# A change to a kernel

A Trainium2 kernel in raw Bass. Each change is traced through the code before it is run; then its result is given, and at the end why.

## The inputs

The reference program's inputs, by name, type and shape:

~~~text
x: float32 [8, 512, 2048]
itok_B_3_7: int32 [8]
L0_cond_weight: float32 [8, 2048, 2048]
L0_ffn_W_res: float32 [16, 2048]
L0_ffn_W_pre: float32 [4, 2048]
L0_ffn_W_post: float32 [4, 2048]
L0_ffn_H_res_base: float32 [4, 4]
L0_ffn_H_pre_base: float32 [4]
L0_ffn_H_post_base: float32 [4]
L0_ffn_gate: float32 [1]
L0_ffn_W_branch: float32 [512, 512]
~~~

## The kernel

This version passes the check below. Parts that the changes do not touch are left out, as marked.

~~~python
from contextlib import ExitStack
import numpy as np
import concourse.bass as bass
from concourse import mybir
F32 = mybir.dt.float32
F32R = mybir.dt.float32r
I32 = mybir.dt.int32
ACT = mybir.ActivationFunctionType
ALU = mybir.AluOpType
AX = mybir.AxisListType.X
P = 128
BATCHES, TOKENS, DIM = 8, 512, 2048
ADAPTERS = 8
STREAMS = 4
C = DIM // STREAMS
TILES = TOKENS // P
CHUNKS = DIM // P
UNIT_CHUNKS = 2
PASS_UNITS = CHUNKS // UNIT_CHUNKS
UNITS = STREAMS * PASS_UNITS
LO_SLOTS = 4
HI_SLOTS = 4
AHEAD = 2
NRES = STREAMS * STREAMS
NLOGIT = NRES + 2 * STREAMS
GATE = NLOGIT
MIX_PAIRS = TILES * 2
OUT_SLOTS = 4
RMS_EPS = 1.1920929e-07
TAU = 0.1
# ... lines 31 to 44 stand in the diff
GATHER_AT = 5
X_AT = {28: (0,), 29: (1,), 30: (2,), 31: (3,), 32: (4,), 33: (5,), 34: (6, 7)}
RMS_AT = 0
# ... lines 48 to 71 left out
    for U, count in table.items():
# ... lines 73 to 78 left out
ASKS, DONES = 9, 10
GROUPS, GROUP = 4, P // 4
END_PLANES = TILES * GROUPS
ROWMAX, LOG, SUM, COLMAX, A, B, INV = range(7)
def build(nc, xt, xn, wt, ids, wall, base, wb, kept, out):
    ctx = ExitStack()
    with ctx:
# ... lines 86 to 89 left out
        def sem(name):
            return ctx.enter_context(nc.semaphore(name))
        def raw_and_low(name, shape):
            place = nc.sbuf_base
# ... lines 94 to 97 left out
        grouped = nc.alloc_sbuf_tensor_at("grouped", [P, GROUPS, TILES, C], F32,
# ... lines 99 to 103 left out
        cond = sb("cond", [P, 2, STREAMS, TILES, C])
        piece = sb("piece", [P, OUT_SLOTS, 2, C])
# ... lines 106 to 114 left out
        ident = sb("ident", [P, P])
        pair_sum = sb("pair_sum", [2 * NLOGIT, NLOGIT])
        base_sb = sb("base_sb", [P, NLOGIT + 1])
        logit = sb("logit", [P, TILES, NLOGIT])
# ... lines 119 to 128 left out
        late_own = nc.alloc_sbuf_tensor_at("late_own", [P, LATE_OWN, 2, C], F32,
# ... lines 130 to 133 left out
        spread_kern = nc.alloc_sbuf_tensor_at("spread_kern", [
            P, GROUPS, TILES * STREAMS, STREAMS], F32, offset=end_kern)
        own_kern = nc.alloc_sbuf_tensor_at("own_kern", [P, GROUPS, TILES * STREAMS], F32,
                                           offset=end_kern + GROUPS * TILES * NRES * 4)
        end_minus = end_kern + GROUPS * TILES * (NRES + STREAMS) * 4
        minus_ident = nc.alloc_sbuf_tensor_at("minus_ident", [P, P], F32R, offset=end_minus)
# ... lines 140 to 146 stand in the diff
            "p (t g m) -> p t g m", g=GROUPS, m=P)
# ... lines 148 to 153 stand in the diff
        assert len(late_out) == LATE_SLOTS
        assert CHUNKS == END_PLANES and LO_SLOTS == OUT_SLOTS == TILES == STREAMS
        acc = [ps(f"acc{t}", [P, C]) for t in range(TILES)]
# ... lines 157 to 163 stand in the diff
        base_in, wall_in, wb_in = sem("base_in"), sem("wall_in"), sem("wb_in")
        const_hi, const_ready = sem("const_hi"), sem("const_ready")
# ... lines 166 to 180 left out
        act_ask, act_done = sem("act_ask"), sem("act_done")
        gate_exp, gate_ready = sem("gate_exp"), sem("gate_ready")
# ... lines 183 to 189 stand in the diff
        cond_grouped = sem("cond_grouped")
        matrix_ready, kern_spread = sem("matrix_ready"), sem("kern_spread")
        mix_block_ready, block_mixed = sem("mix_block_ready"), sem("block_mixed")
        out_ready = sem("out_ready")
        late_turned, late_hi_ready = sem("late_turned"), sem("late_hi_ready")
        late_taken, late_lo_ready = sem("late_taken"), sem("late_lo_ready")
        late_post_ready = sem("late_post_ready")
# ... lines 197 to 203 stand in the diff
        mixed = sem("mixed")
        y_spread = sem("y_spread")
# ... lines 206 to 209 left out
        def wait_unit(eng, b, unit):
            n, u = divmod(unit, PASS_UNITS)
            if isinstance(b, int) and b * UNITS + unit < 0:
                return
            if u < PASS_UNITS - 1:
                eng.wait_ge(unit_done, (b * STREAMS + n) * (PASS_UNITS - 1) + u + 1)
            else:
                eng.wait_ge(acc_done, (b * STREAMS + n + 1) * TILES)
# ... lines 218 to 227 left out
        def _(sp):
            def index(value):
                return value if isinstance(value, int) else sp.snap(value)
            def adapter_of(b):
                return sp.value_load(ids[0:1, bass.ds(b, 1)], min_val=0, max_val=ADAPTERS - 1)
            def load_weights(adapter, b, unit):
                slot = unit % LO_SLOTS
                place = index(adapter * UNITS + unit % UNITS)
                wait_unit(sp, b, unit - LO_SLOTS)
                sp.dma_start(w_raw[:, slot, :, :],
                             wt[bass.ds(place, 1), :, :]
                             .rearrange("a p (k c) -> (a p) k c", k=UNIT_CHUNKS)
                             ).then_inc(w_in[slot], 16)
            def load_x(b, u):
                place = index(b * PASS_UNITS + u)
                wait_unit(sp, b - 1, 3 * PASS_UNITS + u)
                sp.dma_start(x_raw[:, 2 * u:2 * u + 2, :],
# ... lines 245 to 250 stand in the diff
                for g in range(GROUPS):
                    sp.dma_start(grouped[j * GROUP:(j + 1) * GROUP, g, :, :],
                                 cond[g * GROUP:(g + 1) * GROUP, 1, j, :, :]
# ... lines 254 to 274 stand in the diff
                last = isinstance(b, int) and b == BATCHES - 1
                if not end:
                    for k in range(UNIT_CHUNKS):
                        sp.dma_start(x_raw[:, k, :], xt[0, :, k * TOKENS:(k + 1) * TOKENS]
                                     ).then_inc((x_first_in, x_in[0])[k], 16)
                    adapter = adapter_of(b)
                    for k in range(UNIT_CHUNKS):
                        sp.dma_start(w_raw[:, 0, k, :],
                                     wt[bass.ds(index(adapter * UNITS), 1), :,
# ... lines 284 to 292 left out
                for U in range(UNITS):
# ... lines 294 to 296 left out
                    if not end and U == CONSTANTS_IN:
                        sp.dma_start(wall_raw, wall).then_inc(wall_in, 16)
                        sp.dma_start(wb_raw, wb).then_inc(wb_in, 16)
                        sp.dma_start(base_sb[:], base.to_broadcast([P, NLOGIT + 1])
                                     ).then_inc(base_in, 16)
                    if not last:
                        if unit == UNITS - 1:
                            following = adapter_of(b + 1)
                        if unit >= UNITS:
# ... lines 306 to 311 stand in the diff
                                     ).then_inc(late_kept, 16)
            batches(sp, body, ending)
            for slot in range(OUT_SLOTS):
                sp.wait_ge(stored[slot], (BATCHES - 1) * 2 * 16)
            for slot in range(LATE_SLOTS):
                sp.wait_ge(late_added[slot], len(range(slot, LATES * MIX_PAIRS, LATE_SLOTS)) * 16)
            sp.wait_ge(stored_last, (MIX_PAIRS + 1) * 16)
        @block.gpsimd
        def _(pool):
            nc.gpsimd.memset(ident[:], 0.0).then_inc(ident_zero, 1)
# ... lines 322 to 325 left out
            def add_residual(c, q):
                place, slot = c * MIX_PAIRS + q, q % OUT_SLOTS
                residual = xn[bass.ds(place, 1), :, :].rearrange("a p (s c) -> (a p) s c", s=2)
                pool.wait_ge(y_spread, (place + 1) * 2)
                nc.gpsimd.dma_start(piece[:, slot, :, :], residual, accum_op=ALU.add
                                    ).then_inc(residual_in[slot], 16)
            def store(c, q):
                pool.wait_ge(mixed, 1 + c * MIX_PAIRS + q + 1)
                nc.gpsimd.dma_start(out[bass.ds(c * MIX_PAIRS + q, 1), :, :]
# ... lines 335 to 337 left out
            def add_late(r):
                late, q = divmod(r, MIX_PAIRS)
                place, slot = (BATCHES - 2 - late) * MIX_PAIRS + q, r % LATE_SLOTS
                pool.wait_ge(late_spread, (r + 1) * 2)
                pool.wait_ge(stored[q % OUT_SLOTS], (place // OUT_SLOTS + 1) * 16)
                nc.gpsimd.dma_start(out[bass.ds(place, 1), :, :]
# ... lines 344 to 358 stand in the diff
                                    xn[(BATCHES - 1) * MIX_PAIRS + q, :, :]
                                    .rearrange("p (e c) -> p e c", e=2),
                                    accum_op=ALU.add).then_inc(end_added[q], 16)
            for b in range(1, BATCHES):
                spread_at = SPREAD_AT_LATE if b - 1 >= FIRST_LATE else SPREAD_AT
                for U in range(UNITS):
                    for q in range(MIX_PAIRS):
                        if b > 1 and stores_at(b - 2)[q] + 1 == U + UNITS:
                            store(b - 2, q)
                        if stores_at(b - 1)[q] + 1 == U:
                            store(b - 1, q)
# ... lines 370 to 394 stand in the diff
            def w_high(b, unit):
                act.wait_ge(w_in[unit % LO_SLOTS],
                            (b * (UNITS // LO_SLOTS) + unit // LO_SLOTS + 1) * 16)
                wait_unit(act, b, unit - HI_SLOTS)
                nc.scalar.activation(w_hi[:, unit % HI_SLOTS, :, :],
                                     w_raw[:, unit % LO_SLOTS, :, :], ACT.Copy
                                     ).then_inc(w_hi_ready, 1)
            def x_high(b, u):
                act.wait_ge(x_in[u], (b + 1) * 16)
# ... lines 404 to 406 left out
            def first_high():
                for k in range(UNIT_CHUNKS):
                    act.wait_ge((x_first_in, x_in[0])[k], 16)
# ... lines 410 to 414 left out
            def evacuate(b, parity, n, t):
# ... lines 416 to 419 left out
                if n == 0 and not (isinstance(b, int) and b < 2):
                    act.wait_ge(mixed, 1 + (b - 1) * MIX_PAIRS)
# ... lines 422 to 431 left out
            def ending():
                b, c = BATCHES, BATCHES - 1
                first_tile, job = FIRST_LATE * TILES, (BATCHES * STREAMS - 1) * TILES
                asks, dones = c * ASKS, c * DONES
                def weigh(o, i, weight, signal):
                    nc.scalar.activation(o, i, ACT.Copy, scale=weight).then_inc(signal, 1)
                def pre_high(t):
                    act.wait_ge(pre_turned, first_tile + t + 1)
                    if t > 0:
                        act.wait_ge(y_ready, first_tile + t)
                    else:
                        act.wait_ge(late_turned, TILES)
                    nc.scalar.activation(end_t[:, 0, :], y_ps[t % 2][:], ACT.Copy
                                         ).then_inc(pre_hi_ready, 1)
                def pre_low(t):
# ... lines 447 to 456 stand in the diff
                              logit[:, t, NRES + STREAMS + i:NRES + STREAMS + i + 1],
                              y_block_ready)
                def copy_y(t):
# ... lines 460 to 480 stand in the diff
                    act.wait_ge(late_post_ready, LATES)
                    for r in range(2 * k, 2 * k + 2):
                        slot = r % LATE_SLOTS
                        if r >= LATE_SLOTS:
# ... lines 485 to 497 stand in the diff
                for k in range(C // P):
                    act.wait_ge(turn_done, job + k + 1)
# ... lines 500 to 503 left out
                    nc.scalar.activation((cond_t, xpre_t)[k % 2][:, 0, :],
                                         (turn_ps, y_ps[0])[k % 2][:], ACT.Copy
                                         ).then_inc(cond_hi_ready, 1)
                    if k == 1:
                        act.wait_ge(cond_ready, job + TILES)
                        nc.scalar.activation(acc[TILES - 1][:], acc[TILES - 1][:], ACT.Square,
                                             accum_out=ssq[:, TILES - 1, STREAMS - 1:STREAMS]
                                             ).then_inc(acc_free, 1)
                        act.wait_ge(ident_ready, 1)
                        nc.scalar.activation(minus_ident[:], ident[:], ACT.Copy, scale=-1.0
# ... lines 514 to 558 stand in the diff
                    act.wait_ge(project_done, job)
                nc.scalar.activation(cond_t[:, 0, :], turn_ps[:], ACT.Copy
# ... lines 561 to 564 left out
            def copy_logits(b, place):
                act.wait_ge(project_done, b * STREAMS * TILES)
                nc.scalar.activation(place[0:2 * NLOGIT, :], logit_ps[0:2 * NLOGIT, :],
                                     ACT.Copy).then_inc(logit_copied, 1)
# ... lines 569 to 576 left out
            def answer_log_step(asks, k):
                ask = asks + (3 if k == 0 else 6)
                if k > 0:
                    answer(ask, vec[:, LOG, :], vec[:, SUM, :], ACT.Ln)
                    ask = ask + 1
                answer(ask, work[:], work[:], ACT.Exp)
                answer(ask + 1, vec[:, LOG, :], vec[:, SUM, :], ACT.Ln)
                answer(ask + 2, work[:], work[:], ACT.Exp)
            def spread_y(c, q):
                slot, (t, p) = q % OUT_SLOTS, divmod(q, 2)
                act.wait_ge(y_ready, c * TILES + t + 1)
                act.wait_ge(stored[slot], (c * MIX_PAIRS + q) // OUT_SLOTS * 16)
# ... lines 589 to 592 left out
            def spread_first_stream(c, side, q):
                slot, (t, p) = q % OUT_SLOTS, divmod(q, 2)
                act.wait_ge(matrix_made, c + 1)
                act.wait_ge(stored[slot], (c * MIX_PAIRS + q) // OUT_SLOTS * 16)
# ... lines 597 to 600 left out
            def body(b, parity, end):
                last = isinstance(b, int) and b == BATCHES - 1
# ... lines 603 to 608 left out
                asks, dones = (b - 1) * ASKS, (b - 1) * DONES
# ... lines 610 to 662 left out
        def _(dve):
# ... lines 664 to 670 left out
            def x_low(b, u):
                dve.wait_ge(x_hi_ready, b * PASS_UNITS + u + 1)
# ... lines 673 to 676 left out
            def constants():
# ... lines 678 to 689 left out
                nc.vector.tensor_reduce(same_stream[:], by_stream, AX, ALU.add
                                        ).then_inc(masks_ready, 1)
                nc.vector.tensor_reduce(same_token[:], ident[:].rearrange(
                    "p (j k) -> p k j", j=STREAMS), AX, ALU.add).then_inc(masks_ready, 1)
                nc.vector.tensor_copy(select[:], by_stream.unsqueeze(2).to_broadcast(
                    [P, GROUPS, STREAMS, GROUP])).then_inc(masks_ready, 1)
# ... lines 696 to 701 left out
                nc.vector.tensor_scalar(gate[:, 2:3], gate[:, 1:2], -1.0, 1.0, ALU.mult,
                                        ALU.add).then_inc(mixed, 1)
# ... lines 704 to 709 left out
            def body(b, parity, end, alone=False):
# ... lines 711 to 718 left out
                def after(number):
                    dve.wait_ge(step, number)
# ... lines 721 to 743 left out
                def mean_square():
                    dve.wait_ge(acc_free, b * STREAMS * TILES)
                    link(reduce(vec[:, 0, 0:TILES], ssq[:], AX, ALU.add))
                    nc.vector.tensor_scalar(vec[:, 0, 0:TILES], vec[:, 0, 0:TILES], 1.0 / DIM,
                                            RMS_EPS, ALU.mult, ALU.add).then_inc(act_ask, 1)
                    asked[1] += 2
                def statistics():
# ... lines 751 to 766 left out
                    tt(heads, heads, head_b, ALU.subtract).then_inc(act_ask, 1)
# ... lines 768 to 775 left out
                def log_step(k):
# ... lines 777 to 786 left out
                    tt(work_r, source, over_rows(ROWMAX), ALU.subtract).then_inc(act_ask, 1)
# ... lines 788 to 853 left out
                def pre_low(t):
                    dve.wait_ge(pre_hi_ready, c * TILES + t + 1)
                    nc.vector.tensor_tensor(xpre_t[:, 1, :], y_ps[t % 2][:],
                                            xpre_t[:, 0, :].bitcast(F32), ALU.subtract
                                            ).then_inc(pre_lo_ready, 1)
                def mix_term(c, side, q, j):
                    (t, p), slot = divmod(q, 2), q % OUT_SLOTS
                    first_term = 1 if c >= FIRST_LATE else 0
                    if j == first_term:
                        dve.wait_ge(residual_in[slot], (c * 2 + q // OUT_SLOTS + 1) * 16)
# ... lines 864 to 876 left out
                def share_ending():
                    for k in range(C // P):
                        job = (BATCHES * STREAMS - 1) * TILES + k
                        parts = (cond_t, xpre_t)[k % 2]
# ... lines 881 to 892 left out
                    dve.wait_ge(masks_ready, 3)
                    link(tt(spread_kern[:], logit_ps[:, 0:GROUPS * TILES * NRES].rearrange(
                        "p (g f j) -> p g f j", g=GROUPS, j=STREAMS),
                            same_stream[:].unsqueeze(1).unsqueeze(1).to_broadcast(
                                [P, GROUPS, TILES * STREAMS, STREAMS]), ALU.mult))
                    link(reduce(own_kern[:], spread_kern[:], AX, ALU.add))
                    def block_of(t):
                        weights = own_kern[:, :, t * STREAMS:(t + 1) * STREAMS]
                        tt(mix_block[:, t, :, :].rearrange("p g (i k) -> p g i k", i=STREAMS),
                           weights.unsqueeze(3).to_broadcast([P, GROUPS, STREAMS, GROUP]),
                           same_token[:].unsqueeze(1).unsqueeze(1).to_broadcast(
# ... lines 904 to 920 stand in the diff
                if first:
                    dve.wait_ge(first_hi_ready, UNIT_CHUNKS)
# ... lines 923 to 928 left out
                for U in range(UNITS):
                    n, u = divmod(U, PASS_UNITS)
# ... lines 931 to 983 left out
        def _(pe):
            def half_unit(b, U, half):
# ... lines 986 to 988 left out
                if n == 0 and not half:
                    pe.wait_ge(x_lo_ready, b * PASS_UNITS + u + 1)
                for t in range(half * TILES // 2, (half + 1) * TILES // 2):
# ... lines 992 to 1002 left out
                    if u == PASS_UNITS - 1:
                        mm.then_inc(acc_done, 1)
                if half and u < PASS_UNITS - 1:
                    mm.then_inc(unit_done, 1)
            def unit_by_product(u):
# ... lines 1008 to 1025 left out
                mm.then_inc(unit_done, 1)
            def turn(source, plane_job, k):
# ... lines 1028 to 1031 left out
                for t in range(TILES):
                    mm = nc.tensor.transpose(turn_ps[:, t * P:(t + 1) * P],
                                             source[:, t, k * P:(k + 1) * P], ident[:])
                mm.then_inc(turn_done, 1)
            def project(n, k, job, parts=cond_t):
                pe.wait_ge(cond_lo_ready, job + 1)
                chunk = n * (C // P) + k
                nc.tensor.matmul(logit_ps[0:2 * NLOGIT, :], wall_sb[:, chunk, :],
                                 parts[:, 0, :], start=(chunk == 0), stop=False,
                                 skip_group_check=True)
                mm = nc.tensor.matmul(logit_ps[0:NLOGIT, :], wall_sb[:, chunk, 0:NLOGIT],
                                      parts[:, 1, :], start=False, stop=(chunk == CHUNKS - 1),
                                      skip_group_check=True)
                mm.then_inc(project_done, 1)
            def gather(b, place):
                pe.wait_ge(logit_copied, b)
                for t in range(TILES):
                    mm = nc.tensor.matmul(turn_ps[:, t * NLOGIT:(t + 1) * NLOGIT],
                                          place[0:2 * NLOGIT, t * P:(t + 1) * P], pair_sum[:],
                                          start=True, stop=True)
                mm.then_inc(logit_gathered, 1)
            def turn_pre(c, t):
# ... lines 1054 to 1056 left out
                for k in range(C // P):
                    cols = slice(k * P, (k + 1) * P)
                    mm = nc.tensor.transpose(y_ps[t % 2][:, cols], xpre[:, 0, cols], ident[:])
                mm.then_inc(pre_turned, 1)
            def branch(c, t, bank):
                pe.wait_ge(pre_lo_ready, c * TILES + t + 1)
                for k in range(C // P):
                    cols = slice(k * P, (k + 1) * P)
                    high, low = xpre_t[:, 0, cols], xpre_t[:, 1, cols]
                    for m, (stationary, half) in enumerate(((high, 0), (high, 1), (low, 0))):
                        mm = nc.tensor.matmul(bank[:], stationary, wb_sb[:, half, k, :],
                                              start=(k == 0 and m == 0),
                                              stop=(k == C // P - 1 and m == 2))
                mm.then_inc(y_ready, 1)
            def ending():
                first_tile, job = FIRST_LATE * TILES, (BATCHES * STREAMS - 1) * TILES
                def turn_last(k):
# ... lines 1074 to 1079 left out
                    for t in range(TILES):
                        if k == 0 and t == TILES - 1:
                            pe.wait_ge(cond_ready, job + TILES)
                        mm = nc.tensor.transpose((turn_ps, y_ps[0])[k % 2][:, t * P:(t + 1) * P],
# ... lines 1084 to 1100 stand in the diff
                    pe.wait_ge(pre_hi_ready, first_tile + t + 1)
                    nc.tensor.matmul(y_ps[t % 2][:], minus_ident[:], end_t[:, 0, :],
                                     start=False, stop=True, skip_group_check=True
                                     ).then_inc(pre_taken, 1)
                def turn_late(k):
                    late, t = divmod(k, TILES)
                    if late == 0:
                        pe.wait_ge(pre_ready, (BATCHES - 2) * TILES + t + 1)
                    else:
                        pe.wait_ge(late_back, 16)
                    if k == 1:
                        pe.wait_ge(logit_copied, BATCHES)
                    if k == 2:
                        pe.wait_ge(stats_read, BATCHES)
                    if k > 2:
                        pe.wait_ge(late_lo_ready, k - 1)
                    for m in range(C // P):
                        cols = slice(m * P, (m + 1) * P)
                        mm = nc.tensor.matmul(late_turn[k][:, cols], (xpre, late_x)[late][:, t, cols],
                                              ident[:], start=(m == 0), stop=(m == C // P - 1),
                                              skip_group_check=True)
                    mm.then_inc(late_turned, 1)
                def take_late(k):
                    pe.wait_ge(minus_ready, 1)
                    pe.wait_ge(late_hi_ready, k + 1)
                    nc.tensor.matmul(late_turn[k][:], minus_ident[:], late_parts[k % 2][:, 0, :],
                                     start=False, stop=True, skip_group_check=True
                                     ).then_inc(late_taken, 1)
                def multiply(parts, bank):
                    for k in range(C // P):
                        cols = slice(k * P, (k + 1) * P)
                        high, low = parts[:, 0, cols], parts[:, 1, cols]
                        for m, (stationary, half) in enumerate(((high, 0), (high, 1), (low, 0))):
                            mm = nc.tensor.matmul(bank[:], stationary, wb_sb[:, half, k, :],
                                                  start=(k == 0 and m == 0),
                                                  stop=(k == C // P - 1 and m == 2))
                    return mm
                def branch_late(k):
# ... lines 1139 to 1160 stand in the diff
                    for g in range(GROUPS):
                        mm = nc.tensor.matmul(logit_ps[:, g * width:(g + 1) * width],
                                              select[:, g, :, :].rearrange("p j k -> p (j k)"),
# ... lines 1164 to 1178 stand in the diff
                        turn_last(k + 1)
                    project(STREAMS - 1, k, job + k, (cond_t, xpre_t)[k % 2])
                turn_late(0)
# ... lines 1182 to 1216 stand in the diff
                    U, half = divmod(H, 2)
                    n = U // PASS_UNITS
                    if end or U >= BY_PRODUCT:
                        half_unit(b, U, half)
                    elif half == 0:
                        unit_by_product(U)
                    if n > 0 or end:
                        job = (b * STREAMS + n - 1) * TILES
                        plane, side = (n - 1, parity) if n > 0 else (STREAMS - 1, 1 - parity)
                        at = H % (2 * PASS_UNITS)
# ... lines 1227 to 1245 left out
def kernel(x, itok_B_3_7, L0_cond_weight, L0_ffn_W_res, L0_ffn_W_pre, L0_ffn_W_post,
# ... lines 1247 to 1254 left out
    xn = x.reshape(BATCHES, TILES, P, 2, 2 * C).transpose(0, 1, 3, 2, 4)
    xn = xn.reshape(BATCHES, MIX_PAIRS, P, 2 * C).copy()
# ... lines 1257 to 1280 left out
    last = got[-1].reshape(TILES, 2, STREAMS, GROUP, 2, C).transpose(0, 1, 4, 3, 2, 5)
# ... lines 1282 to 1285 left out
~~~

## The check

Each version is built for the chip and then run in the instruction-level simulator with its race detector on. The run must end, and the outputs must be finite and agree with the reference within bounds. A version can fail by a data race, a semaphore race, a deadlock, NaN or inf, wrong values, a read of memory that it has not written, or a refusal by the build. The simulator fills memory that was never written with NaN and refuses most reads of bytes that still belong to an earlier tile.

## Change 1, to the kernel above

~~~diff
--- before.py
+++ after.py
@@ -31,14 +31,16 @@
 LATES = 2
 FIRST_LATE = BATCHES - 1 - LATES
 LATE_TILES = LATES * TILES
-LATE_OWN, LATE_SLOTS = 3, 5
+LATE_OWN, LATE_SLOTS = 3, 11
+COPIED = 10
+MIX_ORDER = tuple(range(COPIED, 16)) + tuple(range(COPIED))
+BLOCK_ORDER = (2, 3, 0, 1)
 BLOCKS = 2
 FAST = 24
 FIRST_X = 3
 CONSTANTS_IN, CONSTANTS_AT = 2, 6
 BY_PRODUCT = 2
 WARM_UP = 32
-SUMS_AFTER = 2
 TURN_AT = {True: (0, 1, 2, 3), False: (1, 5, 8, 11)}
 PROJECT_AT = {True: (1, 2, 3, 4), False: (4, 8, 11, 15)}
 SPLIT_AT = {True: (0, 0, 1, 1), False: (1, 3, 4, 6)}
@@ -140,7 +142,8 @@
         assert end_minus + P * 4 <= (
             w_hi_place + HI_SLOTS * UNIT_CHUNKS * C * 4)
         end_out = x_raw
-        end_c, end_term = cond[:, 1, :, :, :], cond[:, 0, :, :, :]
+        end_c = cond[:, 1, :, :, :]
+        pre_diag = cond[:, 0, 0, :, :].rearrange("p t (j m) -> p t j m", j=STREAMS)
         mix_block = w_raw[:, 0:2, :, :].rearrange("p s k c -> p (s k c)").rearrange(
             "p (t g m) -> p t g m", g=GROUPS, m=P)
         y_block = w_raw[:, 2:4, :, :].rearrange("p s k c -> p (s k c)").rearrange(
@@ -148,6 +151,8 @@
         y_sb = piece[:].rearrange("p s e c -> p (s e) c")
         late_out = [late_own[:, i, :, :] for i in range(LATE_OWN)]
         late_out += [piece[:, i, :, :] for i in range(OUT_SLOTS // 2, OUT_SLOTS)]
+        for j in range(1, STREAMS):
+            late_out += [cond[:, 0, j, 2 * h:2 * h + 2, :] for h in range(2)]
         end_t = nc.alloc_sbuf_tensor_at("end_t", [P, 2, C], F32R, offset=xpre_place)
         late_parts = (cond_t, xpre_t)
         late_x = w_raw[:, 0:2, :, :].rearrange("p s k c -> p (s k) c")
@@ -157,7 +162,8 @@
         logit_ps = ps("logit_ps", [P, C])
         turn_ps = ps("turn_ps", [P, C])
         y_ps = [ps(f"y_ps{i}", [P, C]) for i in range(2)]
-        end_bank = acc + y_ps
+        end_bank = (turn_ps, acc[3], acc[0], acc[1], acc[2], y_ps[0], y_ps[1], logit_ps)
+        sum_bank = acc[TILES - 1]
         late_turn = [y_ps[1]] + [(turn_ps, logit_ps)[k % 2] for k in range(1, LATE_TILES)]
         w_in = [sem(f"w_in{i}") for i in range(LO_SLOTS)]
         x_in = [sem(f"x_in{i}") for i in range(PASS_UNITS)]
@@ -183,7 +189,7 @@
         pre_ready, pre_turned = sem("pre_ready"), sem("pre_turned")
         pre_hi_ready, pre_lo_ready = sem("pre_hi_ready"), sem("pre_lo_ready")
         y_ready = sem("y_ready")
-        pre_weighed, pre_taken = sem("pre_weighed"), sem("pre_taken")
+        pre_spread, pre_taken = sem("pre_spread"), sem("pre_taken")
         minus_ready, masks_ready = sem("minus_ready"), sem("masks_ready")
         y_copied, y_block_ready = sem("y_copied"), sem("y_block_ready")
         base_summed, base_ready = sem("base_summed"), sem("base_ready")
@@ -197,7 +203,6 @@
         late_y_ready, late_spread = sem("late_y_ready"), sem("late_spread")
         late_added = [sem(f"late_added{i}") for i in range(LATE_SLOTS)]
         matrix_made = sem("matrix_made")
-        pre_summed = [sem(f"pre_summed{i}") for i in range(TILES)]
         late_kept, late_back = sem("late_kept"), sem("late_back")
         end_added = [sem(f"end_added{i}") for i in range(MIX_PAIRS)]
         step = sem("step")
@@ -245,6 +250,10 @@
                              xt[bass.ds(place, 1), :, :]
                              .rearrange("a p (k s) -> (a p) k s", k=UNIT_CHUNKS)
                              ).then_inc(x_in[u], 16)
+            def load_last_residual(q):
+                wait_unit(sp, BATCHES - 1, 3 * PASS_UNITS + q)
+                sp.dma_start(end_out[:, 2 * q:2 * q + 2, :], xn[(BATCHES - 1) * MIX_PAIRS + q, :, :]
+                             .rearrange("p (e c) -> p e c", e=2)).then_inc(x_in[q], 16)
             def group_cond(j):
                 if j == STREAMS - 1:
                     sp.wait_ge(cond_ready, BATCHES * STREAMS * TILES)
@@ -254,21 +263,22 @@
                                  ).then_inc(cond_grouped, 16)
             def store_planes(n, number):
                 q, e = divmod(n, 2)
-                sp.wait_ge(out_ready, n + number)
+                sp.wait_ge(out_ready, MIX_ORDER.index(n) + number)
                 sp.dma_start(out[(BATCHES - 1) * MIX_PAIRS + q, :, e * C:(e + number) * C]
                              .rearrange("p (e c) -> p e c", e=number),
                              end_out[:, n:n + number, :]).then_inc(stored_last, 16)
             def ending():
+                load_last_residual(MIX_PAIRS - 1)
                 sp.wait_ge(acc_done, BATCHES * STREAMS * TILES)
                 sp.wait_ge(late_kept, 16)
                 sp.dma_start(late_x, kept.rearrange("p (t c) -> p t c", t=TILES)
                              ).then_inc(late_back, 16)
                 for j in range(STREAMS):
                     group_cond(j)
-                for q in range(MIX_PAIRS - 1):
-                    store_planes(2 * q, 2)
-                for e in range(2):
-                    store_planes(END_PLANES - 2 + e, 1)
+                for n in MIX_ORDER[0:END_PLANES - 2:2]:
+                    store_planes(n, 2)
+                for n in MIX_ORDER[END_PLANES - 2:]:
+                    store_planes(n, 1)
             def rows(t, place):
                 return t[bass.ds(place, 1), :, :].rearrange("a p (s c) -> (a p) s c", s=2)
             def body(b, parity, end):
@@ -306,6 +316,8 @@
                             load_weights(following, b, unit)
                     if not last and U > 3 * PASS_UNITS:
                         load_x(b + 1, U - 3 * PASS_UNITS - 1)
+                    if last and U - 3 * PASS_UNITS - 1 in range(COPIED // 2, MIX_PAIRS):
+                        load_last_residual(U - 3 * PASS_UNITS - 1)
                     if last and U == 0:
                         sp.wait_ge(pre_ready, (FIRST_LATE + 1) * TILES)
                         sp.dma_start(kept.rearrange("p (t c) -> p t c", t=TILES), xpre[:]
@@ -344,15 +356,6 @@
                                     .rearrange("a p (s c) -> (a p) s c", s=2),
                                     late_out[slot], accum_op=ALU.add
                                     ).then_inc(late_added[slot], 16)
-            def sum_pre(t, j):
-                pool.wait_ge(pre_weighed, (t + 1) * STREAMS)
-                if j > 1:
-                    pool.wait_ge(pre_summed[t], (j - 1) * 16)
-                nc.gpsimd.dma_start(end_term[:, 0, t, :], end_term[:, j, t, :], accum_op=ALU.add
-                                    ).then_inc(pre_summed[t], 16)
-            def add_late_tile(k):
-                add_late(2 * k)
-                add_late(2 * k + 1)
             def add_end(q):
                 pool.wait_ge(base_ready, 2 * q + 2)
                 nc.gpsimd.dma_start(end_out[:, 2 * q:2 * q + 2, :],
@@ -370,25 +373,20 @@
                         if U == spread_at[q]:
                             add_residual(b - 1, q)
             store(BATCHES - 2, MIX_PAIRS - 1)
-            sum_pre(0, 1)
-            sum_pre(1, 1)
-            sum_pre(0, 2)
-            sum_pre(2, 1)
-            sum_pre(1, 2)
-            add_late_tile(0)
-            sum_pre(0, 3)
-            sum_pre(3, 1)
-            sum_pre(2, 2)
-            sum_pre(1, 3)
-            add_late_tile(1)
-            sum_pre(3, 2)
-            sum_pre(2, 3)
-            add_late_tile(2)
-            sum_pre(3, 3)
-            for k in range(3, LATE_TILES):
+            def add_late_tile(k):
+                add_late(2 * k)
+                add_late(2 * k + 1)
+            for k in range(4):
                 add_late_tile(k)
-            for q in range(MIX_PAIRS):
-                add_end(q)
+            add_end(0)
+            add_end(1)
+            add_late_tile(4)
+            add_end(2)
+            add_late_tile(5)
+            add_late_tile(6)
+            add_end(3)
+            add_end(4)
+            add_late_tile(7)
         @block.scalar
         def _(act):
             nc.scalar.preload_act_table_set("natural_log_exp_and_others")
@@ -447,10 +445,10 @@
                     act.wait_ge(pre_taken, t + 1)
                     nc.scalar.activation(end_t[:, 1, :], y_ps[t % 2][:], ACT.Copy
                                          ).then_inc(pre_lo_ready, 1)
-                def weigh_streams(t):
+                def spread_pre(t):
                     for j in range(STREAMS):
-                        weigh(end_term[:, j, t, :], end_c[:, j, t, :],
-                              logit[:, t, NRES + j:NRES + j + 1], pre_weighed)
+                        weigh(pre_diag[:, t, j, :], ident[:],
+                              logit[:, t, NRES + j:NRES + j + 1], pre_spread)
                 def spread_post(t):
                     for i in range(STREAMS):
                         weigh(y_block[:, t, :, i * GROUP:(i + 1) * GROUP], select[:, :, i, :],
@@ -460,21 +458,18 @@
                     act.wait_ge(y_ready, first_tile + t + 1)
                     nc.scalar.activation(y_sb[:, t, :], y_ps[t % 2][:], ACT.Copy
                                          ).then_inc(y_copied, 1)
-                def late_halves(k):
-                    parts = late_parts[k % 2]
+                def late_high(k):
                     act.wait_ge(late_turned, k + 1)
                     if k < 2:
                         act.wait_ge(project_done, job + C // P)
                     else:
                         act.wait_ge(late_y_ready, k - 1)
-                    nc.scalar.activation(parts[:, 0, :], late_turn[k][:], ACT.Copy
+                    nc.scalar.activation(late_parts[k % 2][:, 0, :], late_turn[k][:], ACT.Copy
                                          ).then_inc(late_hi_ready, 1)
+                def late_low(k):
                     act.wait_ge(late_taken, k + 1)
-                    nc.scalar.activation(parts[:, 1, :], late_turn[k][:], ACT.Copy
+                    nc.scalar.activation(late_parts[k % 2][:, 1, :], late_turn[k][:], ACT.Copy
                                          ).then_inc(late_lo_ready, 1)
-                def pre_halves(t):
-                    pre_high(t)
-                    pre_low(t)
                 def spread_late(k):
                     late, t = divmod(k, TILES)
                     act.wait_ge(late_y_ready, k + 1)
@@ -485,13 +480,13 @@
                             act.wait_ge(late_added[slot], r // LATE_SLOTS * 16)
                         for s in range(2):
                             i = 2 * (r % 2) + s
-                            nc.scalar.activation(late_out[slot][:, s, :], acc[k % TILES][:],
+                            nc.scalar.activation(late_out[slot][:, s, :], acc[k % 3][:],
                                                  ACT.Copy, scale=late_post[:, late, t, i:i + 1]
                                                  ).then_inc(late_spread, 1)
                 def copy_base(n):
                     act.wait_ge(base_summed, n + 1)
-                    nc.scalar.activation(end_out[:, n, :], end_bank[n % len(end_bank)][:],
-                                         ACT.Copy).then_inc(base_ready, 1)
+                    nc.scalar.activation(end_out[:, n, :], sum_bank[:], ACT.Copy
+                                         ).then_inc(base_ready, 1)
                 act.wait_ge(acc_done, job + TILES)
                 nc.scalar.activation(cond[:, 1, STREAMS - 1, TILES - 1, :], acc[TILES - 1][:],
                                      ACT.Copy).then_inc(cond_ready, 1)
@@ -514,45 +509,66 @@
                                              ).then_inc(minus_ready, 1)
                 answer_rms(asks, dones)
                 copy_logits(b, end_logit)
-                late_halves(0)
+                late_high(0)
+                late_low(0)
                 answer_softmaxes(asks)
+                late_high(1)
                 answer_log_step(asks, 0)
-                late_halves(1)
                 act.wait_ge(mixed, 1 + c * MIX_PAIRS)
-                weigh_streams(0)
-                late_halves(2)
-                weigh_streams(1)
-                late_halves(3)
-                weigh_streams(2)
+                spread_pre(0)
+                late_low(1)
+                spread_pre(1)
+                late_high(2)
+                spread_post(0)
+                spread_late(0)
+                pre_high(0)
+                spread_pre(2)
+                pre_low(0)
+                late_low(2)
+                late_high(3)
+                spread_late(1)
+                spread_post(1)
+                spread_pre(3)
                 for slot in range(OUT_SLOTS):
                     act.wait_ge(stored[slot], (BATCHES - 1) * 2 * 16)
-                spread_late(0)
-                late_halves(4)
-                weigh_streams(3)
-                spread_late(1)
-                late_halves(5)
+                copy_y(0)
+                pre_high(1)
+                spread_post(2)
+                spread_post(3)
+                pre_low(1)
+                late_low(3)
+                copy_base(0)
+                late_high(4)
                 spread_late(2)
-                late_halves(6)
+                copy_y(1)
+                copy_base(1)
                 spread_late(3)
-                pre_halves(0)
-                late_halves(7)
+                copy_base(2)
+                late_low(4)
+                pre_high(2)
+                answer_log_step(asks, 1)
+                copy_base(3)
+                pre_low(2)
+                copy_base(4)
                 spread_late(4)
-                answer_log_step(asks, 1)
-                copy_y(0)
-                pre_halves(1)
+                late_high(5)
+                late_high(6)
+                copy_y(2)
+                late_low(5)
+                copy_base(5)
+                late_low(6)
+                pre_high(3)
                 spread_late(5)
-                copy_y(1)
-                pre_halves(2)
+                copy_base(6)
                 spread_late(6)
-                copy_y(2)
-                pre_halves(3)
+                copy_base(7)
+                pre_low(3)
+                late_high(7)
+                copy_base(8)
+                copy_y(3)
+                late_low(7)
+                copy_base(9)
                 spread_late(7)
-                spread_post(0)
-                copy_y(3)
-                for t in range(1, TILES):
-                    spread_post(t)
-                for n in range(END_PLANES):
-                    copy_base(n)
             def split_turned(job):
                 act.wait_ge(turn_done, job + 1)
                 if not (isinstance(job, int) and job == 0):
@@ -904,17 +920,23 @@
                                [P, GROUPS, STREAMS, GROUP]), ALU.mult
                            ).then_inc(mix_block_ready, 1)
                     def add_base(n):
-                        dve.wait_ge(end_added[n // 2], 16)
-                        dve.wait_ge(block_mixed, n + 1)
-                        tt(end_out[:, n, :], end_bank[n % len(end_bank)][:], end_out[:, n, :],
+                        bank = end_bank[MIX_ORDER.index(n) % len(end_bank)]
+                        if n < COPIED:
+                            dve.wait_ge(end_added[n // 2], 16)
+                        else:
+                            dve.wait_ge(x_in[n // 2], (BATCHES + 1) * 16)
+                        dve.wait_ge(block_mixed, MIX_ORDER.index(n) + 1)
+                        tt(end_out[:, n, :], bank[:], end_out[:, n, :],
                            ALU.add).then_inc(out_ready, 1)
                     dve.wait_ge(late_turned, LATE_TILES)
-                    block_of(0)
-                    for t in range(TILES):
-                        if t + 1 < TILES:
-                            block_of(t + 1)
-                        for g in range(GROUPS):
-                            add_base(t * GROUPS + g)
+                    block_of(BLOCK_ORDER[0])
+                    block_of(BLOCK_ORDER[1])
+                    for place, n in enumerate(MIX_ORDER):
+                        if place == 2:
+                            block_of(BLOCK_ORDER[2])
+                        if place == 6:
+                            block_of(BLOCK_ORDER[3])
+                        add_base(n)
                 if alone:
                     share_ending()
                     return
@@ -1084,17 +1106,19 @@
                                                  end_c[:, STREAMS - 1, t, k * P:(k + 1) * P],
                                                  ident[:])
                     mm.then_inc(turn_done, 1)
-                def turn_last_pre(t):
-                    pe.wait_ge(pre_summed[t], (STREAMS - 1) * 16)
+                def weigh_and_turn(t):
+                    pe.wait_ge(pre_spread, (t + 1) * STREAMS)
                     if t == 1:
                         pe.wait_ge(late_lo_ready, 1)
                     if t > 1:
                         pe.wait_ge(y_copied, t - 1)
                     for k in range(C // P):
                         cols = slice(k * P, (k + 1) * P)
-                        mm = nc.tensor.matmul(y_ps[t % 2][:, cols], end_term[:, 0, t, cols],
-                                              ident[:], start=(k == 0), stop=(k == C // P - 1),
-                                              skip_group_check=True)
+                        for j in range(STREAMS):
+                            mm = nc.tensor.matmul(y_ps[t % 2][:, cols], end_c[:, j, t, cols],
+                                                  pre_diag[:, t, j, :], start=(k == 0 and j == 0),
+                                                  stop=(k == C // P - 1 and j == STREAMS - 1),
+                                                  skip_group_check=True)
                     mm.then_inc(pre_turned, 1)
                 def take_pre(t):
                     pe.wait_ge(minus_ready, 1)
@@ -1139,22 +1163,35 @@
                     pe.wait_ge(late_lo_ready, k + 1)
                     if k == 0:
                         pe.wait_ge(acc_free, BATCHES * STREAMS * TILES)
-                    if k >= TILES:
-                        pe.wait_ge(late_spread, (k - TILES + 1) * STREAMS)
-                    multiply(late_parts[k % 2], acc[k % TILES]).then_inc(late_y_ready, 1)
+                    if k > 2:
+                        pe.wait_ge(late_spread, (k - 2) * STREAMS)
+                    multiply(late_parts[k % 2], acc[k % 3]).then_inc(late_y_ready, 1)
                 def branch_last(t):
                     pe.wait_ge(pre_lo_ready, first_tile + t + 1)
                     multiply(end_t, y_ps[t % 2]).then_inc(y_ready, 1)
+                def y_product(n, bank):
+                    pe.wait_ge(y_block_ready, (n // GROUPS + 1) * STREAMS)
+                    pe.wait_ge(y_copied, n // GROUPS + 1)
+                    return nc.tensor.matmul(bank[:], y_block[:, n // GROUPS, n % GROUPS, :],
+                                            y_sb[:, n // GROUPS, :], start=True, stop=False,
+                                            skip_group_check=True)
                 def sum_base(n):
-                    t, bank = n // GROUPS, n % len(end_bank)
-                    pe.wait_ge(y_block_ready, (t + 1) * STREAMS)
-                    if n == 0:
+                    if n > 0:
+                        pe.wait_ge(base_ready, n)
+                    y_product(n, sum_bank).then_inc(base_summed, 1)
+                def keep_base(n):
+                    bank = end_bank[MIX_ORDER.index(n)]
+                    if bank is turn_ps:
+                        pe.wait_ge(late_lo_ready, LATE_TILES - 1)
+                    elif bank is sum_bank:
+                        pe.wait_ge(base_ready, COPIED)
+                    elif bank is acc[2]:
+                        pe.wait_ge(late_spread, (LATE_TILES - 2) * STREAMS)
+                    elif bank is acc[0]:
+                        pe.wait_ge(late_spread, (LATE_TILES - 1) * STREAMS)
+                    elif bank is acc[1]:
                         pe.wait_ge(late_spread, LATE_TILES * STREAMS)
-                    if n >= len(end_bank):
-                        pe.wait_ge(base_ready, n - len(end_bank) + 1)
-                    nc.tensor.matmul(end_bank[bank][:], y_block[:, t, n % GROUPS, :],
-                                     y_sb[:, t, :], start=True, stop=True
-                                     ).then_inc(base_summed, 1)
+                    y_product(n, bank)
                 def spread_matrix():
                     pe.wait_ge(matrix_ready, 1)
                     width = TILES * NRES
@@ -1164,15 +1201,14 @@
                                               kern[:], start=True, stop=True)
                     mm.then_inc(kern_spread, 1)
                 def mix_group(n):
-                    t, bank = n // GROUPS, n % len(end_bank)
-                    pe.wait_ge(mix_block_ready, t + 1)
-                    if n < len(end_bank):
-                        pe.wait_ge(base_ready, max(range(n, END_PLANES, len(end_bank))) + 1)
-                    if n >= len(end_bank):
-                        pe.wait_ge(out_ready, n - len(end_bank) + 1)
-                    nc.tensor.matmul(end_bank[bank][:], mix_block[:, t, n % GROUPS, :],
-                                     grouped[:, n % GROUPS, t, :], start=True, stop=True
-                                     ).then_inc(block_mixed, 1)
+                    tile, place = n // GROUPS, MIX_ORDER.index(n)
+                    pe.wait_ge(mix_block_ready, BLOCK_ORDER.index(tile) + 1)
+                    if place >= len(end_bank):
+                        pe.wait_ge(out_ready, place - len(end_bank) + 1)
+                    nc.tensor.matmul(end_bank[place % len(end_bank)][:],
+                                     mix_block[:, tile, n % GROUPS, :],
+                                     grouped[:, n % GROUPS, tile, :], start=(n < COPIED),
+                                     stop=True, skip_group_check=True).then_inc(block_mixed, 1)
                 turn_last(0)
                 for k in range(C // P):
                     if k + 1 < C // P:
@@ -1182,35 +1218,56 @@
                 gather(BATCHES, end_logit)
                 take_late(0)
                 turn_late(1)
+                turn_late(2)
                 branch_late(0)
-                for k in range(1, 6):
-                    take_late(k)
-                    turn_late(k + 1)
-                    branch_late(k)
-                turn_last_pre(0)
+                take_late(1)
+                weigh_and_turn(0)
+                turn_late(3)
+                branch_late(1)
+                take_pre(0)
+                take_late(2)
+                weigh_and_turn(1)
+                branch_last(0)
+                branch_late(2)
+                pe.wait_ge(masks_ready, 3)
+                take_pre(1)
+                take_late(3)
+                sum_base(0)
+                turn_late(4)
+                branch_last(1)
+                sum_base(1)
+                branch_late(3)
+                sum_base(2)
+                take_late(4)
+                weigh_and_turn(2)
+                sum_base(3)
+                branch_late(4)
+                take_pre(2)
+                sum_base(4)
+                turn_late(5)
+                turn_late(6)
+                weigh_and_turn(3)
+                branch_last(2)
+                take_late(5)
+                sum_base(5)
                 take_late(6)
-                take_pre(0)
+                branch_late(5)
+                sum_base(6)
+                branch_late(6)
+                sum_base(7)
+                take_pre(3)
                 turn_late(7)
-                branch_late(6)
-                branch_last(0)
-                turn_last_pre(1)
+                sum_base(8)
+                branch_last(3)
                 take_late(7)
+                sum_base(9)
+                keep_base(10)
                 branch_late(7)
-                take_pre(1)
-                branch_last(1)
-                for t in range(2, TILES):
-                    turn_last_pre(t)
-                    take_pre(t)
-                    branch_last(t)
-                pe.wait_ge(masks_ready, 3)
-                pe.wait_ge(y_copied, TILES)
-                for n in range(END_PLANES - SUMS_AFTER):
-                    sum_base(n)
+                for n in (12, 14, 15, 13, 11):
+                    keep_base(n)
                 spread_matrix()
-                for n in range(END_PLANES - SUMS_AFTER, END_PLANES):
-                    sum_base(n)
                 pe.wait_ge(cond_grouped, GROUPS * STREAMS * 16)
-                for n in range(END_PLANES):
+                for n in MIX_ORDER:
                     mix_group(n)
             def body(b, parity, end):
                 for H in range(2 * UNITS):
~~~

### Trace

1. The diff, hunk by hunk.
- Constants: `LATE_SLOTS` 5 to 11; `COPIED`, `MIX_ORDER` and `BLOCK_ORDER` are new.
- `pre_diag` (view of `cond[:, 0, 0]`) replaces `end_term`; six `cond[:, 0, j]` halves join `late_out`.
- `end_bank` is reordered over eight PSUM tiles; `sum_bank = acc[3]`.
- Semaphore `pre_spread` replaces `pre_weighed`; `pre_summed` goes.
- SP: `load_last_residual` (`x_raw`, `x_in`), and a new store order.
- Pool: `sum_pre` goes; `add_late` and `add_end` are interleaved, `add_end` only for q 0..4.
- ACT: `spread_pre`, `late_high`/`late_low`, `acc[k % 3]`, a single sum bank, and a reordered ending.
- DVE: `add_base` and `block_of` order.
- PE: `weigh_and_turn`, `y_product`, `keep_base`, `mix_group`, and a reordered ending.

2. `MIX_ORDER` is 10..15 then 0..9. Pair stores take n = 10, 12, 14, 0, 2, 4, 6 with waits 2, 4, ..., 14; single stores take 8 and 9 with waits 15 and 16. That is 9 DMAs, and the final `(MIX_PAIRS + 1) * 16` is 9 * 16. The count agrees.

3. Is `x_in[q]` reached for q = 5..7? Eight batch loads give 128; the ninth gives 144 = `(BATCHES + 1) * 16`. In the last body U - 25 takes 5 at U=30 and 6 at U=31; `ending` issues q=7. Each load waits for its last-pass unit through `wait_unit`, the same release that `load_x` uses. Planes 10..15 go only through these loads; 0..9 through `copy_base` and `add_end(0..4)`, whose `end_added` is awaited only for `n < COPIED`. Closed.

4. `pre_diag`: shape [P, 4, 4, 128], exactly the 4 * 512 elements of `cond[:, 0, 0]`. Its writer is `spread_pre`, after `act.wait_ge(mixed, 1 + c * MIX_PAIRS)` = 57, which covers the mixing of batch 6, the last printed consumer of parity 0. `weigh_and_turn(t)` waits `(t + 1) * STREAMS`: 4, 8, 12, 16. The product is `end_c.T @ diag`, summed over j into fp32 PSUM, one `start` per bank at k=0, j=0; later columns find clear bits and overwrite, as the Trainium skill's PSUM page states for `first_mm`. The slots `cond[:, 0, 1..3]` are disjoint from `pre_diag`. Correct.

5. Can PE and ACT wait on each other? First trips: `turn_late(0)`, `take_late(0)`, `turn_late(1)`, `turn_late(2)`, `branch_late(0)` against `late_high(0)`, `late_low(0)`, `late_high(1)`, `spread_pre(0)`, `late_low(1)`. `late_low(1)` needs `take_late(1)`, which needs only `late_high(1)`. `pre_high(0)` needs `late_turned` 4, given by `turn_late(3)`, which needs `late_lo_ready` 2, already passed. Middle: `late_high(4)` needs turned 5; PE reaches `turn_late(4)` after `sum_base(0)`, which needs `y_copied` 1, given by ACT earlier. `sum_base(3)` needs `base_ready` 3, and `copy_base(2)` stands before `late_low(4)` on ACT. `branch_late(4)` needs `late_spread` 8, which `spread_late(0)` and `(1)` give. Last: `copy_base(9)` needs `sum_base(9)` behind `take_late(7)`, which needs `late_high(7)`, earlier on ACT. No cycle appears.

6. PSUM reuse. `keep_base(10)` uses `turn_ps`, last read by `late_low(6)`: `late_lo_ready` 7, matching `LATE_TILES - 1`. `acc[2]` was last read by k=5, 24 signals, matching `(8 - 2) * 4`; `acc[0]` by k=6, 28; `acc[1]` by k=7, 32. `acc[3]` waits for ten base copies; `y_ps[0]` holds tile 2's result, whose copy is covered by `y_copied` 4 for planes 12..15. Each keeps its partial sum until `mix_group` adds with `start=False`. Places 6 and 7 (n = 0, 1) use `start=True`. Sound.

7. `late_out` slot reuse. For `r >= 11` the wait is `late_added[slot] >= r // 11 * 16`; r=11 waits slot 0 at 16. `add_late_tile(0)` is early on Pool, so this is met. The final waits use `range(slot, 16, 11)`. Counts agree.

8. First use of each slot is another matter. `late_out` is `late_own` 0..2, then `piece[:, 2]` as slot 3 and `piece[:, 3]` as slot 4. In the old order the loop `for slot in range(OUT_SLOTS): act.wait_ge(stored[slot], (BATCHES - 1) * 2 * 16)` stood before `spread_late(0)`. In the new order `spread_late(0)` and `spread_late(1)` stand before that loop. Does `spread_late(1)` touch `piece`? k=1 gives r = 2, 3. r=2 is slot 2, `late_own`. r=3 is slot 3, `piece[:, 2]`. So ACT writes `piece[:, 2]` ahead of the `stored` waits.

9. Who else has `piece[:, 2]`? `store(6, 6)` has slot `6 % 4` = 2: a Pool DMA to `out` from that piece slot, signalling `stored[2]` up to 14 * 16 = 224. Is its completion ordered before the write by another wait?
- `spread_late(1)` waits `late_y_ready` 2 and `late_post_ready` 2; its `late_added` wait is skipped, as 3 < 11.
- `mixed` 57 shows that DVE finished producing the piece, not that the DMA finished reading it.
- `spread_y(6, 6)` and `spread_first_stream` ask `54 // 4 * 16` = 208, the store before that one.
- `add_late(6)` on Pool asks `(54 // 4 + 1) * 16` = 224, but it belongs to `add_late_tile(3)` and signals nothing to ACT in time. SP asks for 224 only at its very end.
- The PE chain to `late_y_ready` 2 runs through `late_lo_ready`, `pre_spread`, `acc_free` and `stats_read`; none of these shows a `stored` wait in the printed lines.
So a DMA read of `piece[:, 2]` and an ACT write of it stand unordered. The DMA page of the Trainium skill says the ordering an author has is the completion semaphore, and that semaphore is not consulted here. `copy_y(0)`, which writes `piece` slot 0, does come after the loop, so only slot 3 escapes.

10. Remaining places. `select` is read by `spread_post(0)` earlier than before; the masks' position relative to the `mixed` signals is partly in omitted lines, so nothing is charged there. `mix_block` over `late_x` stays covered by `late_turned` 8 on DVE. Operands are legal: ACT reads PSUM and writes SBUF, and Pool touches only DMA.

11. Weighing. Build, counts, banks and progress hold on the printed lines. The one fault is the early `spread_late(1)` write into `piece[:, 2]` against the last store of that slot. Even if the store usually lands first in time, no semaphore says so, and the race detector is expected to report it. The forecast is a data race; the residual doubt is an ordering in the omitted lines.

Verdict before the run: it fails with a data race (chance of passing: 12 in 100).

### Result

The version failed with a data race.

~~~text
RaceCondition: Single-core race (core 0)
WRITE(piece) without proper synchronization with prior op READ(piece) that updates stored2 to 224, but this WRITE only waited on stored2 >= 208. The prior op is SDMA packets on SWDGE queue 0 (qPoolDynamic) engines 0,1,2,3,4,5,6,7,8,9,10,11,12,13,14,15 (#110 on engine 0).
Prior Instruction I-2731 :  PL DMACopy wait:S[mixed]>=56 out=[dt.float32@out_set+7077888:[[1024, 128], [1, 1024]]] in=[dt.float32@piece_set+2048:[[4096, 128], [1, 1024]]] queue=qPoolDynamic mode=Copy oob_is_err=True cce_op=AluOpType.bypass single_packet=False ant_dge_precooked=False  update:S[stored2]+=16
Current Instruction I-5123 : ACT Activation out=[dt.float32@piece_set+2048:[[4096, 128], [1, 512]]] in=[dt.float32@acc1_set:[[512, 128], [1, 512]], 0, dt.float32@late_post_set+6:[[32, 128], [1, 1]], 0] func=ActivationFunctionType.Copy  update:S[late_spread]++1
~~~

## Trying a fix

Steps 8 and 9 of the trace found this: I-5123 is the `r = 3` write of `spread_late(1)` at `piece_set+2048`, I-2731 is `store(6, 6)`. The 224 belongs to that store; the 208 is what ACT had waited for. The existing `stored` loop has to stand before `spread_late(1)`.

~~~diff
--- before.py
+++ after.py
@@ -527,9 +527,9 @@
                 late_low(2)
                 late_high(3)
+                for slot in range(OUT_SLOTS):
+                    act.wait_ge(stored[slot], (BATCHES - 1) * 2 * 16)
                 spread_late(1)
                 spread_post(1)
                 spread_pre(3)
-                for slot in range(OUT_SLOTS):
-                    act.wait_ge(stored[slot], (BATCHES - 1) * 2 * 16)
                 copy_y(0)
                 pre_high(1)
~~~

ACT now waits for 224 on every `stored` semaphore before its first late write into `piece`; slot 4 and the `copy_y` writes stay behind the same loop. No deadlock follows: the stores of batch 6 need `mixed` up to 57, which ACT has already waited for, and Pool issues them before any late add. No count or space changes. The doubt left is a second fault in the reordered ending, likely in lines left out. Chance of passing: 85 in 100.

The patched version passed the check.

The run confirms that the `stored` waits ahead of `spread_late(1)` remove the race and that the new order completes; it was not run on a chip. The patch cures the fault and keeps the change. "has to stand before" is too strong: r = 3 needs only `stored[2]` at 224, so a wait on that semaphore alone would do. The moved loop also holds `spread_post(1)` and `spread_pre(3)` behind all four slots' stores, an overlap given up.

## Why change 1 failed

The rule comes from the message and the Trainium skill's DMA page: the completion semaphore, awaited directly or through a chain of waits, orders a DMA against a later access of its bytes by a compute engine, and here ACT had not awaited it at 224. Before the change the `stored` loop stood ahead of `spread_late(0)`, and so ahead of every late write into `piece`. A chip could store overwritten bytes (not run).

The trace in hindsight. The forecast was right, for the real cause. Steps 8 and 9 decided it.

Step 5 is false in "which needs only `late_high(1)`": `take_late` also has `pe.wait_ge(minus_ready, 1)` and queues behind `branch_late(0)`. Step 9 is false in listing `spread_y(6, 6)` as a waiter: it would ask `y_ready` 28, but the ending counts from `first_tile` = 20 and its four `branch_last` calls end at 24, so for batch 6 the 208 likely comes from `spread_first_stream`, whose call stands in left-out lines. Step 10 is false in "Pool touches only DMA": Pool also runs `nc.gpsimd.memset(ident[:], 0.0)`. Its "ACT reads PSUM and writes SBUF" is not the whole either: `spread_pre` reads `ident[:]` from SBUF, and the `ACT.Square` call writes `acc[TILES - 1]` in PSUM. Both engines may do so, and the operands stay legal.

Step 9's PE chain and step 10's `select` doubt rested partly on left-out lines. The message settles the first. The patched version keeps `spread_post(0)` where the change put it and drew no complaint. Its pass also bears out the counts of steps 2 to 7 in the simulator.

To carry over. When a change moves a write ahead of a block of waits, list the buffer slots that its loop indices reach and check that the last DMA reading or writing each slot is still ordered before that write, for example by a wait on its completion semaphore or by a chain that leads from one.
